# A change to a kernel

A Trainium2 kernel in raw Bass. Each change is traced through the code before it is run; then its result is given, and at the end why.

## The inputs

The reference program's inputs, by name, type and shape:

~~~text
x: float32 [128, 64, 128]
ctx_1024: float32 [128, 64, 128]
mask_1x1xSxS2_ik0: int32 [1, 1, 64, 64]
L0_attn_Wq: float32 [128, 128]
L0_attn_Wk: float32 [128, 128]
L0_attn_Wv: float32 [128, 128]
L0_attn_Wo: float32 [128, 128]
L0_xattn_Wq: float32 [128, 128]
L0_xattn_bq: float32 [128]
L0_xattn_Wk: float32 [128, 128]
L0_xattn_bk: float32 [128]
L0_xattn_Wv: float32 [128, 128]
L0_xattn_bv: float32 [128]
L0_xattn_Wo: float32 [128, 128]
L0_xattn_bo: float32 [128]
L0_ffn_gate_W: float32 [8, 128]
L0_ffn_gate_b: float32 [8]
L0_ffn_wi_W: float32 [512, 128]
L0_ffn_wi_b: float32 [512]
L0_ffn_wo_W: float32 [128, 512]
L0_ffn_wo_b: float32 [128]
L0_ffn_lora_A: float32 [8, 4, 128]
L0_ffn_lora_B: float32 [8, 512, 4]
L1_attn_Wq: float32 [128, 128]
L1_attn_bq: float32 [128]
L1_attn_Wk: float32 [128, 32]
L1_attn_bk: float32 [32]
L1_attn_Wv: float32 [128, 32]
L1_attn_bv: float32 [32]
L1_attn_Wc: float32 [32, 64]
L1_attn_We: float32 [64, 32]
L1_attn_Wo: float32 [128, 128]
L1_attn_bo: float32 [128]
L1_attn_gamma: float32 [128]
L1_attn_beta: float32 [128]
L1_xattn_Wq: float32 [128, 128]
L1_xattn_Wkv: float32 [256, 128]
L1_xattn_Wout: float32 [128, 128]
L1_xattn_lna_g: float32 [128]
L1_xattn_lna_b: float32 [128]
L1_xattn_lnb_g: float32 [8]
L1_xattn_lnb_b: float32 [8]
L1_xattn_Wqh: float32 [8, 8]
L1_xattn_bqh: float32 [8]
L1_xattn_Wkh: float32 [8, 8]
L1_xattn_bkh: float32 [8]
L1_xattn_Wvh: float32 [8, 8]
L1_xattn_bvh: float32 [8]
L1_xattn_theta: float32 []
L1_xattn_threshold: float32 []
L1_xattn_factor: float32 []
L1_xattn_temp: float32 []
L1_ffn_cn_w1: float32 [128, 128]
L1_ffn_cn_b1: float32 [128]
L1_ffn_cn_w2: float32 [128, 64]
L1_ffn_cn_b2: float32 [64]
L1_ffn_cn_w3: float32 [64, 32]
L1_ffn_cn_b3: float32 [32]
L1_ffn_cn_w4: float32 [32, 1]
L1_ffn_cn_b4: float32 [1]
L1_ffn_gc_w1: float32 [128, 64]
L1_ffn_gc_b1: float32 [64]
L1_ffn_gc_w2: float32 [64, 32]
L1_ffn_gc_b2: float32 [32]
L1_ffn_gc_w3: float32 [32, 1]
L1_ffn_gc_b3: float32 [1]
L1_ffn_adaptive_range: float32 [1]
L2_attn_m1_in_w: float32 [512, 128]
L2_attn_m1_conv_w: float32 [256, 4]
L2_attn_m1_conv_b: float32 [256]
L2_attn_m1_xproj_w: float32 [40, 256]
L2_attn_m1_dt_w: float32 [256, 8]
L2_attn_m1_dt_b: float32 [256]
L2_attn_m1_Alog: float32 [256, 16]
L2_attn_m1_D: float32 [256]
L2_attn_m1_out_w: float32 [128, 256]
L2_attn_m2_in_w: float32 [512, 128]
L2_attn_m2_conv_w: float32 [256, 4]
L2_attn_m2_conv_b: float32 [256]
L2_attn_m2_xproj_w: float32 [40, 256]
L2_attn_m2_dt_w: float32 [256, 8]
L2_attn_m2_dt_b: float32 [256]
L2_attn_m2_Alog: float32 [256, 16]
L2_attn_m2_D: float32 [256]
L2_attn_m2_out_w: float32 [128, 256]
L2_attn_norm_g: float32 [128]
L2_attn_norm_b: float32 [128]
L2_attn_ffn_g: float32 [128]
L2_attn_ffn_b: float32 [128]
L2_attn_ff1_w: float32 [512, 128]
L2_attn_ff1_b: float32 [512]
L2_attn_ff2_w: float32 [128, 512]
L2_attn_ff2_b: float32 [128]
L2_xattn_Wq: float32 [128, 512]
L2_xattn_Wk: float32 [128, 512]
L2_xattn_Wv: float32 [128, 512]
L2_xattn_Wo: float32 [512, 128]
L2_xattn_bo: float32 [128]
L2_ffn_w_router: float32 [128]
L2_ffn_W_qkv: float32 [384, 128]
L2_ffn_W_out: float32 [128, 128]
L2_ffn_g1: float32 [128]
L2_ffn_g2: float32 [128]
L2_ffn_W1: float32 [341, 128]
L2_ffn_W2: float32 [341, 128]
L2_ffn_W3: float32 [128, 341]
L3_attn_W_qkv: float32 [128, 4096]
L3_attn_W_out: float32 [2048, 128]
L3_xattn_wq_w: float32 [128, 128]
L3_xattn_wq_b: float32 [128]
L3_xattn_wk_w: float32 [128, 128]
L3_xattn_wk_b: float32 [128]
L3_xattn_wv_w: float32 [128, 128]
L3_xattn_wv_b: float32 [128]
L3_xattn_out_w: float32 [128, 128]
L3_xattn_out_b: float32 [128]
L3_ffn_router_w: float32 [128, 8]
L3_ffn_w1: float32 [8, 128, 256]
L3_ffn_w2: float32 [8, 256, 128]
~~~

## The kernel

This version passes the check below. Parts that the changes do not touch are left out, as marked.

~~~python
import math
from contextlib import ExitStack
import numpy as np
import concourse.bass as bass
from concourse import mybir
from concourse.alu_op_type import AluOpType as ALU
F32 = mybir.dt.float32
BF16 = mybir.dt.bfloat16
I32 = mybir.dt.int32
ACT = mybir.ActivationFunctionType
AX = mybir.AxisListType.X
P = 128
D = 128
S = 64
TPG = 4
GT = TPG * P
# ... lines 17 to 20 left out
        def sb(name, shape, dt=F32):
            return ctx.enter_context(nc.sbuf_tensor(name, shape, dt))
        self.nc, self.NG, self.NT = nc, groups, groups * TPG
        pad = self.NT + 2 * TPG
        self.X = sb("X", [P, pad, D])
        self.Y = sb("Y", [P, pad, D])
# ... lines 27 to 32 left out
        self.ident = sb("ident", [P, P])
# ... lines 34 to 42 left out
    def sb(self, name, shape, dt=F32):
        return self.ctx.enter_context(self.nc.sbuf_tensor(f"{self.name}_{name}", shape, dt))
    def ps(self, name, shape):
        return self.ctx.enter_context(self.nc.psum_tensor(f"{self.name}_{name}", shape, F32))
    def sem(self, name):
        self.sems.append(self.nc.alloc_semaphore(name=f"{self.name}_{name}"))
        return self.sems[-1]
def bc(ap, shape):
    return ap.to_broadcast(shape)
# ... lines 52 to 90 left out
    def __init__(self, C, sc, eps, second=None):
        self.C, self.eps, self.second = C, eps, second
        self.shifted, self.rooted = sc.sem("shifted_var"), sc.sem("rooted_var")
    def dve(self, dve):
        C, nc = self.C, self.C.nc
# ... lines 96 to 120 left out
        self.C, self.eps, self.mean_square = C, eps, mean_square
        self.shifted, self.rooted = sc.sem("shifted_var"), sc.sem("rooted_var")
    def dve(self, dve):
        C, nc = self.C, self.C.nc
# ... lines 125 to 142 left out
NH, HD = 16, 8
# ... lines 144 to 148 left out
def attn16_table(C, name, mode, W, kT_dram=None):
    nc = C.nc
    rope, mask, rank = mode == "rope", mode == "mask", mode == "rank"
# ... lines 152 to 155 left out
    with ExitStack() as ctx:
        sc = Scope(nc, ctx, name)
        sb, ps, sem = sc.sb, sc.ps, sc.sem
# ... lines 159 to 204 left out
        out_done, out_read, scaled, begun = sem("out_done"), sem("out_read"), sem("scaled"), sem("begun")
# ... lines 206 to 476 left out
        def _(pool):
# ... lines 478 to 492 left out
            def router_terms(w, par, first=False):
                at = bass.ds(w * UT, UT)
# ... lines 495 to 550 left out
        def _(dve):
# ... lines 552 to 611 left out
            def residual(w, i, u):
                dve.wait_ge(out_done, w + 1)
                rows_ = res[:, bass.ds(w * UT, UT), :]
# ... lines 615 to 693 left out
def attn16_linear(C, name, W):
# ... lines 695 to 699 left out
    with ExitStack() as ctx:
        sc = Scope(nc, ctx, name)
        sb, ps, sem = sc.sb, sc.ps, sc.sem
# ... lines 703 to 706 left out
        both, bv32w = sb("both", [32, D]), sb("bv32w", [32, P])
# ... lines 708 to 727 left out
        out_done, out_read, scaled, begun = sem("out_done"), sem("out_read"), sem("scaled"), sem("begun")
# ... lines 729 to 919 left out
        def _(dve):
# ... lines 921 to 954 left out
            def residual(w):
                dve.wait_ge(base_ready, w + 1)
                dve.wait_ge(out_done, w + 1)
                rows_ = C.Y[:, bass.ds(w * UT, UT), :]
# ... lines 959 to 991 left out
        self.C, self.nc, self.bank, self.src, self.scale, self.shift = C, C.nc, bank, src, scale, shift
# ... lines 993 to 1021 left out
def rows(t, i):
    return t[:, bass.ds(i * TPG, TPG), :]
PAIR = 2 * TPG
def affine_norm(C, name, gamma_d, beta_d):
    nc = C.nc
    with ExitStack() as ctx:
# ... lines 1028 to 1031 left out
        loaded, begun = sc.sem("loaded"), sc.sem("begun")
# ... lines 1033 to 1076 left out
def gated_ffn(C, name, W):
# ... lines 1078 to 1080 left out
    NF = len(chunks)
    with ExitStack() as ctx:
        sc = Scope(nc, ctx, name)
        sb, ps, sem = sc.sb, sc.ps, sc.sem
# ... lines 1085 to 1088 left out
        ps_j, ps_o = ps("ps_j", [P, GT]), ps("ps_o", [P, GT])
# ... lines 1090 to 1153 left out
NE = 8
# ... lines 1155 to 1166 left out
def lora_ffn(C, name, W):
    nc = C.nc
    F = W["wi"].shape[1]
    NF = F // P
    R = W["B"].shape[0] // NF
    RE = R // NE
    with ExitStack() as ctx:
        sc = Scope(nc, ctx, name)
        sb, ps, sem = sc.sb, sc.ps, sc.sem
# ... lines 1176 to 1180 left out
        low, lowT = sb("low", [P, TPG, NF, R]), sb("lowT", [P, GT])
        hid = sb("hid", [P, NF, GT])
        st, mv = sb("st", [P, TPG, 6]), sb("mv", [P, TPG, 2])
        ps_j, ps_o = ps("ps_j", [P, GT]), ps("ps_o", [P, GT])
# ... lines 1185 to 1190 left out
        begun = sem("begun")
# ... lines 1192 to 1271 left out
        def _(dve):
# ... lines 1273 to 1275 left out
            def front(j):
                for p in range(TPG):
                    n = j * TPG + p
                    last = nc.vector.tensor_scalar(xn[:, p, :], C.X[:, n, :], C.RS[:, bass.ds(n, 1)],
                                                   C.NM[:, bass.ds(n, 1)], ALU.mult, ALU.add)
                last.then_inc(xn_ready, 1)
# ... lines 1282 to 1306 left out
def topk_ffn(C, name, W):
    nc = C.nc
    F = W["w1"].shape[2]
    NF = F // P
    with ExitStack() as ctx:
        sc = Scope(nc, ctx, name)
        sb, ps, sem = sc.sb, sc.ps, sc.sem
        w1, w2, wr = sb("w1", [P, NE, F]), sb("w2", [P, NE, NF, D]), sb("wr", [P, NE])
        falling = sb("falling", [P, NE])
        prob, rest = sb("prob", [P, TPG, NE]), sb("rest", [P, TPG, NE])
# ... lines 1317 to 1322 left out
        ps_j = ps("ps_j", [P, GT])
# ... lines 1324 to 1433 left out
def attn64(C, name, W, groups_of_heads, q_per_kv, kT_dram=None):
# ... lines 1435 to 1443 left out
    START = [("q", n, 0) for n in range(NJ)] + [("k", n, 0) for n in range(NK)] + [("v", n, 0) for n in range(NV)]
    START += [("q", n, 1) for n in range(2)]
    HALF0 = len(START) // 2
    MID = PER // 2
    PAIRS_ = 2 * HG
    NX = 2 * PAIRS_
    with ExitStack() as ctx:
        sc = Scope(nc, ctx, name)
        sb, ps, sem = sc.sb, sc.ps, sc.sem
# ... lines 1453 to 1465 left out
        ps_out, ps_j = ps("ps_out", [P, TPG, D]), ps("ps_j", [P, GT])
        spare = [ps_j[:], ps_o[:, 0, :], ps_o[:, 1, :], ps_t[:, 0, :], ps_t[:, 1, :]]
        bank = [ps_j[:]] + [ps_o[:, n, :] for n in range(MID - 1)] + [ps_j[:]] + [ps_t[:, n, :] for n in range(MID - 1)]
# ... lines 1469 to 1475 left out
        out_done, out_read, begun, scaled_rows = sem("out_done"), sem("out_read"), sem("begun"), sem("scaled_rows")
# ... lines 1477 to 1513 left out
        def _(pe):
# ... lines 1515 to 1517 left out
            def project(kind, n, g, hg, par, gpar, to):
                if kind == "q":
                    last = nc.tensor.matmul(to, wq[:, hg * NJ + n, :], xnT[:, gpar, :], start=True, stop=True)
                elif kind == "k":
                    last = nc.tensor.matmul(to, wk[:, hg * NK + n, :], kvb[:, gpar, :], start=True, stop=True)
                else:
                    for q in range(VSEQ):
                        for half in range(2):
                            last = nc.tensor.matmul(
                                to[HW * half:HW * half + HW, q * NK * HW:(q + 1) * NK * HW],
                                kvb[:, gpar, (n * VSEQ + q) * S:(n * VSEQ + q + 1) * S],
                                wv[:, half, hg * NK * HW:(hg + 1) * NK * HW], start=True, stop=True)
                last.then_inc(proj_done, 1)
            def chunk(i, s, k):
                kind, n, ahead = chunks(s)[k]
# ... lines 1533 to 1660 left out
        def take_chunk(eng, copy, scaled, x, s, k):
            kind, n, ahead = chunks(s)[k]
            eng.wait_ge(proj_done, chunk_count(x, k))
            take(eng, copy, scaled, kind, n, (s // 2 + ahead) % 2, bank[k]).then_inc(taken[k % 2], 1)
        def take_start(eng, copy, scaled, odd):
            for n in range(odd, len(START), 2):
                kind, m, pp = START[n]
# ... lines 1668 to 1670 left out
        def _(act):
# ... lines 1672 to 1684 left out
            def probs_copy(x):
                act.wait_ge(pT_done, x + 1)
                nc.scalar.activation(pT[:].rearrange("p t j q -> p t (j q)"), ps_t[:], ACT.Copy).then_inc(pT_ready, 1)
# ... lines 1688 to 1690 left out
            def output_copy(x):
                act.wait_ge(oT_done, x + 1)
                nc.scalar.activation(oT[:].rearrange("p t j q -> p t (j q)"), ps_o[:], ACT.Copy).then_inc(oT_ready, 1)
# ... lines 1694 to 1728 left out
        def _(pool):
            def divide(x, par):
                pool.wait_ge(summed, x + 1)
                pool.sem_inc(begun, 1)
# ... lines 1733 to 1738 left out
        def _(dve):
# ... lines 1740 to 1744 left out
            def shift(x, s):
                out = s1[:, s % 2, :, :, :]
                raw = ps_s[:].rearrange("p a (t j k) -> p t a j k", t=UT, k=S)
                halves = out.rearrange("p t (j a) k -> p t a j k", a=2)
                most = mx[:].rearrange("p t (j a) -> p t a j", a=2)
                dve.wait_ge(scores_done, x + 1)
                if not cross:
# ... lines 1752 to 1759 left out
                    nc.vector.tensor_tensor(out, out, bc(mx[:].unsqueeze(3), [P, UT, UH, S]),
                                            ALU.subtract).then_inc(shifted, 1)
# ... lines 1762 to 1806 left out
def coupled_ffn(C, name, W):
    nc = C.nc
    NSET, NPAIR = 4, C.NG // 2
    PT, PC = 2 * TPG, 2 * GT
# ... lines 1811 to 1814 left out
    with ExitStack() as ctx:
        sc = Scope(nc, ctx, name)
        sb, ps, sem = sc.sb, sc.ps, sc.sem
# ... lines 1818 to 1821 left out
        perm, reach, pick = sb("perm", [P, P]), sb("reach", [P, 1]), sb("pick", [P, 2])
# ... lines 1823 to 1829 left out
        bank = ps("bank", [P, NSET, 2, GT])
# ... lines 1831 to 1844 left out
        first = [j // NSET * STEPS + OFFSET[j % NSET] for j in range(NPAIR)]
# ... lines 1846 to 1852 left out
        def _(sp):
            for to, of in loads:
                sp.dma_start(to, of).then_inc(loaded, 16)
        @block.tensor
        def _(pe):
# ... lines 1858 to 1865 left out
            def global_layer(n, to, w, of):
                pe.wait_ge(g_act, n)
                nc.tensor.matmul(to, w, of, start=True, stop=True).then_inc(g_done, 1)
# ... lines 1869 to 1936 left out
        def _(act):
# ... lines 1938 to 1940 left out
            def enter(q, r):
                act.wait_ge(xT_done[q], r + 1)
                nc.scalar.activation(cur[:, q, :], bank[:, q, :, :].rearrange("p e n -> p (e n)"), ACT.Copy).then_inc(cur_ready[q], 1)
            def layer(q, done, l):
                act.wait_ge(l_done[q], done + 1)
                both = bank[:, q, :, :].rearrange("p e n -> p (e n)")
# ... lines 1947 to 1956 left out
            nc.scalar.activation(mean[:], bank[:, NSET - 1, 0, 0:NSEQ], ACT.Copy).then_inc(g_act, 1)
            for t in slots:
# ... lines 1959 to 1964 left out
                if t == 0:
                    act.wait_ge(g_done, 2)
                    nc.scalar.activation(gh0[:], bank[0:S, NSET - 1, 1, 0:NSEQ], ACT.Gelu, bias=gb0[:, 0:1]).then_inc(g_act, 1)
                if t == 1:
                    act.wait_ge(g_done, 3)
                    nc.scalar.activation(gh1[:], bank[0:32, NSET - 1, 0, 0:NSEQ], ACT.Gelu, bias=gb1[:, 0:1]).then_inc(g_act, 1)
                if t == 2:
                    act.wait_ge(g_done, 4)
                    nc.scalar.activation(gain[:], bank[:, NSET - 1, 1, 0:NSEQ], ACT.Tanh, scale=0.5, bias=gb2[:, 0:1]).then_inc(g_act, 1)
        @block.gpsimd
        def _(pool):
            pool.wait_ge(prepared, 1)
            for j in range(NPAIR):
                at = slice(j * PT, (j + 1) * PT)
# ... lines 1979 to 1985 left out
        def _(dve):
# ... lines 1987 to 2010 left out
            def leave(j, q, r):
                dve.wait_ge(back_done[q], r + 1)
                to = C.X[:, j * PT:(j + 1) * PT, :]
                tensor(to, bank[:, q, :, :].rearrange("p e (t d) -> p (e t) d", d=D), to, ALU.add).then_inc(back_read[q], 1)
# ... lines 2015 to 2020 left out
            for t in slots:
                for j, n in steps(t):
# ... lines 2023 to 2027 left out
                    elif n and l == 4:
                        update(q, r, c)
                if t == 2:
                    dve.wait_ge(g_act, 4)
                    ts(gain[:], gain[:], reach7[:, 0:1], 0.1, ALU.mult, ALU.add)
                    dve.drain()
# ... lines 2034 to 2054 stand in the diff
        hT = sb("hT", [P, SPG, PADW])
# ... lines 2056 to 2064 stand in the diff
        ps_dA, ps_C, ps_y = ps("ps_dA", [P, 3, GT]), ps("ps_C", [P, GT]), ps("ps_y", [P, NHF, GT])
        ps_j, ps_k = ps("ps_j", [P, GT]), ps("ps_k", [P, GT])
        bank = (ps_j, ps_k)
# ... lines 2068 to 2080 stand in the diff
        block = ctx.enter_context(nc.Block())
        loads = [(g, "g"), (be, "be"), (in_w, "in_w"), (taps, "taps"), (conv_b, "conv_b"), (xp, "xp"),
                 (dt_b, "dt_b"), (A, "A"), (Dp, "D"), (out_w, "out_w"), (pick_row, "pick_row")]
        if not first:
            loads.append((flip, "flip"))
        n_loaded = 16 * (len(loads) + 1)
        rank_rows = slice(32, 32 + DTR)
        both = [P, NHF, GT]
        @block.sync
        def _(sp):
# ... lines 2091 to 2113 stand in the diff
            nc.gpsimd.memset(hT[:], 0.0).then_inc(prepared, 1)
            nc.gpsimd.memset(dBx[:], 0.0).then_inc(dBx_ready, FREE_STATES)
            pool.drain()
            def hold():
                pool.sem_inc(begun, 1)
            def multiply(to, one, other):
                return nc.gpsimd.tensor_tensor(to, one, other, ALU.mult)
            def state(j, s, par, in_prologue=False):
                slot = s // CHUNK % SLOTS
                if s % CHUNK == 0:
                    pool.wait_ge(B_loaded[slot], j * 32 + (s // FREE_STATES * 16 + 16))
# ... lines 2125 to 2131 stand in the diff
                    pool.wait_ge(ln_ready, j + 1)
                    hold()
                    nc.gpsimd.tensor_tensor(dt[:, par, :, :], x[:], ln[:], ALU.add)
                elif s == 12:
                    pool.wait_ge(excess, j + 1)
                    hold()
                    nc.gpsimd.tensor_tensor(v[:], v[:], e[:], ALU.add)
                    pool.drain()
                elif s == 13:
                    multiply(v[:], v[:], r[:])
                    pool.drain()
                elif s == 14:
# ... lines 2144 to 2150 stand in the diff
            for s in range(AHEAD):
                state(0, s, 0, True)
            with pool.Fori(0, C.NG // 2) as pair:
                for par in range(2):
                    i = pair * 2 + par
                    for s in range(AHEAD, NS):
# ... lines 2157 to 2161 left out
        def _(pe):
            pe.wait_ge(loaded, n_loaded)
            pe.wait_ge(prepared, n_prepared)
            def turn(j):
                pe.wait_ge(xn_ready, j + 1)
                for p in range(TPG):
                    to = ps_j[:, p * P:(p + 1) * P]
                    if first:
                        last = nc.tensor.transpose(to, xn[:, p, :], C.ident[:])
# ... lines 2171 to 2179 stand in the diff
                if step == 1:
                    last.then_inc(xs_done, 1)
            def gate(j, m):
                pe.wait_ge(x_ready, j + 1)
                nc.tensor.matmul(bank[m][:], in_w[:, DI + m * P:DI + (m + 1) * P], hT[:, :, NTAP - 1:], start=True,
                                 stop=True).then_inc(z_done, 1)
# ... lines 2186 to 2220 stand in the diff
                elif s == 7:
# ... lines 2222 to 2262 stand in the diff
        def _(act):
            if first:
                scales.act(act)
            act.wait_ge(loaded, n_loaded)
            nc.scalar.activation(A[:], A[:], ACT.Exp).then_inc(a_ready, 1)
            act.wait_ge(prepared, n_prepared)
            seqs = lambda t: t.rearrange("p (s n) -> p s n", n=S)[:, :, 1:]
            def exponentials():
                nc.scalar.preload_act_table_set("natural_log_exp_and_others")
# ... lines 2272 to 2283 left out
            def copy_rows(j):
                act.wait_ge(xT_done, j + 1)
                nc.scalar.activation(hT[:, :, NTAP - 1:], ps_j[:].rearrange("p (s n) -> p s n", n=S), ACT.Identity,
                                     scale=g[:, 0:1], bias=be[:, 0:1]).then_inc(hT_ready, 1)
            def state(j, s, par):
                for m in range(NHF):
                    h = 2 * s + m
                    back = 3 if h >= 2 else 2
# ... lines 2292 to 2358 stand in the diff
                    for s in range(AHEAD, NS):
                        state(i, s, par)
# ... lines 2361 to 2370 stand in the diff
                scales.dve(dve)
            nc.vector.memset(mark[:, 0:1], 0.0).then_inc(scaled, 1)
            dve.wait_ge(loaded, n_loaded)
            for k in range(NTAP):
# ... lines 2375 to 2381 stand in the diff
            nc.vector.memset(mark[:, 3:4], 0.0).then_inc(yc_ready, FREE_ROWS)
# ... lines 2383 to 2414 stand in the diff
                    weigh(0, s - 1, False)
            with dve.Fori(0, C.NG // 2) as pair:
                for par in range(2):
                    i = pair * 2 + par
# ... lines 2419 to 2425 stand in the diff
                    dve.wait_ge(y_added, i * NS + NS)
                    nc.vector.tensor_tensor(q[:], sz[:, par, :, :], ps_y[:], ALU.mult).then_inc(y_ready, 1)
                    weigh(i + 1, 0)
                    scan(i + 1, 2)
                    weigh(i + 1, 1)
# ... lines 2431 to 2437 stand in the diff
    nc = C.nc
    with ExitStack() as ctx:
        sc = Scope(nc, ctx, name)
# ... lines 2441 to 2469 left out
def gelu_ffn(C, name, W):
    nc = C.nc
    F = W["w1"].shape[1]
    NF = F // P
    with ExitStack() as ctx:
        sc = Scope(nc, ctx, name)
        sb, ps, sem = sc.sb, sc.ps, sc.sem
# ... lines 2477 to 2480 left out
        ps_j, ps_o, ps_h = ps("ps_j", [P, GT]), ps("ps_o", [P, GT]), ps("ps_h", [P, NF, GT])
# ... lines 2482 to 2490 left out
        def _(sp):
            for to, of in loads:
                sp.dma_start(to, of).then_inc(loaded, 16)
# ... lines 2494 to 2540 left out
FT = 16
# ... lines 2542 to 2548 left out
def focus_block(C, name, ctx_rows, W):
    nc = C.nc
    with ExitStack() as ctx:
        sc = Scope(nc, ctx, name)
        sb, ps, sem = sc.sb, sc.ps, sc.sem
# ... lines 2554 to 2601 left out
        sums_in, summed, y_ready, y_done, y_read, x_ready = (
            sem(n) for n in ("sums_in", "summed", "y_ready", "y_done", "y_read", "x_ready"))
        begun = sem("begun")
# ... lines 2605 to 2624 left out
        def _(sp):
            for r in range(4):
                for b in range(2):
                    at = (2 * r + b) * FT
                    sp.dma_start(xr[at:at + FT, :, :], C.X[S * b:S * b + FT, r:C.NT:4, :]).then_inc(rows_in[0], 16)
# ... lines 2630 to 2635 left out
            for r in range(4):
                for b in range(2):
                    at = (2 * r + b) * FT
                    sp.dma_start(C.X[S * b:S * b + FT, r:C.NT:4, :], xr[at:at + FT, :, :]).then_inc(returned, 16)
                    sp.dma_start(C.MV[S * b:S * b + FT, r:C.NT:4, :], mv[at:at + FT, 0, :, :]).then_inc(returned, 16)
            sp.wait_ge(returned, 256)
        @block.tensor
        def _(pe):
# ... lines 2644 to 2678 left out
            def project(ph, n):
                j, it, ch = job(ph, n)
                if it:
                    pe.wait_ge(cur_added, before(ph, n - ph["chunks"] + 1))
                    pe.wait_ge(kv_taken, j - ph["chunks"] + 1)
                elif ph["first"]:
                    pe.wait_ge(e_cur, 16 + ch * 2 + 2)
                    pe.wait_ge(e_vals, 8 + ch + 1)
                else:
                    pe.wait_ge(e_cur, 2 * ch + 2)
                    pe.wait_ge(e_vals, ch + 1)
                nc.tensor.matmul(ps_a[:, 0, :], centred_q[:], cur[ch], start=True, stop=True)
                nc.tensor.matmul(ps_a[:, 1, :], centred_k[:], keys[ch], start=True, stop=True).then_inc(qk_done, 1)
# ... lines 2692 to 2711 left out
            def scores(ph, n):
                j, _, _ = job(ph, n)
                pe.wait_ge(qk_ready, j + 1)
                for t in range(4):
                    for g in range(4):
                        pair = 4 * t + g
# ... lines 2718 to 2851 left out
        def _(act):
# ... lines 2853 to 2970 left out
            def values_y(i):
                if i % 2:
                    act.wait_ge(e_v_done, 8 + (i + 1) // 2)
                    nc.scalar.activation(vals[:, i // 2, :], ps_t[:, 1, :], ACT.Copy).then_inc(e_vals, 1)
# ... lines 2975 to 2983 left out
        def _(pool):
            nc.gpsimd.memset(vbd[:], 0.0).then_inc(prepared, 1)
            pool.wait_ge(loaded, n_loaded)
            pool.sem_inc(begun, 1)
            def rotated(n, to, ring):
                pool.wait_ge(e_read, n + 1)
                pool.sem_inc(begun, 1)
# ... lines 2991 to 2995 left out
            def squares(ph, n):
                j, _, _ = job(ph, n)
                pool.wait_ge(qk_taken, j + 1)
                pool.sem_inc(begun, 1)
                if j:
                    pool.wait_ge(var_done, j)
                    pool.sem_inc(begun, 1)
                nc.gpsimd.tensor_tensor(square[:], qk[:, j % 3, :, :], qk[:, j % 3, :, :], ALU.mult).then_inc(squared, 1)
            def scale_rows(ph, n):
                j, _, _ = job(ph, n)
                pool.wait_ge(spread_ready, j + 1)
                pool.sem_inc(begun, 1)
                nc.gpsimd.tensor_tensor(qk[:, j % 3, :, :], qk[:, j % 3, :, :], spread[:], ALU.mult).then_inc(normed, 1)
            def update(ph, n):
# ... lines 3010 to 3013 left out
                pool.sem_inc(begun, 1)
                nc.gpsimd.tensor_tensor(cur[ch], cur[ch], got[it][:, ch, :], ALU.add).then_inc(cur_added, 1)
                if it == 1:
                    x = changes(ph, n)
                    if x >= 2:
                        pool.wait_ge(change_read, x - 1)
                        pool.sem_inc(begun, 1)
                    nc.gpsimd.tensor_tensor(change[x % 2], got[1][:, ch, :], got[0][:, ch, :], ALU.subtract).then_inc(changed, 1)
# ... lines 3022 to 3038 left out
        def _(dve):
# ... lines 3040 to 3127 left out
            def shift(ph, n):
# ... lines 3129 to 3135 left out
                tt(wide(s1[:, j % 2, :, :]), wide(ps_s[:]), bc(mx[:].unsqueeze(3), [P, RG, 4 * HR, 32]),
                   ALU.subtract).then_inc(scores_read, 1)
# ... lines 3138 to 3228 left out
            for c in range(FCHUNKS):
                chosen(c, 0).then_inc(y_ready, 1)
# ... lines 3231 to 3252 left out
def constants():
# ... lines 3254 to 3277 left out
    bias = np.where(rel <= 0, slopes.astype(np.float32)[:, None, None] * rel, np.float32(-BIG))
    bias = bias.reshape(4, 2, 2, 2, S, S).transpose(0, 2, 1, 3, 4, 5).reshape(32, S, S)
    c["table_a3"] = twice(bias).reshape(P, 4, UH, S)
    perm = np.zeros((P, P), np.float32)
    quarter = np.arange(D // 4)
    for to, of, sign in ((0, 2, 1), (1, 3, -1), (2, 0, -1), (3, 1, 1)):
# ... lines 3284 to 3292 stand in the diff
    base = (200.0 * (10.0 ** (mel / 2595.0) - 1.0) / 1000.0).astype(np.float32)
    c["base"] = base[np.arange(P) % HD // 2].reshape(P, 1)
    head = np.kron(np.eye(NH), np.ones((HD, HD)))
    c["centre"] = (np.eye(P) - head / HD).astype(np.float32)
    c["mean8"] = (head / HD).astype(np.float32)
# ... lines 3298 to 3307 left out
def layouts(v):
# ... lines 3309 to 3370 left out
    halves = lambda x: np.ascontiguousarray(x.reshape(NHF, P, -1).transpose(1, 0, 2))
    for d in ("m1", "m2"):
        m = lambda n: v[f"L2_attn_{d}_{n}"]
        a[d + "_in_w"] = np.ascontiguousarray(m("in_w").T)
        a[d + "_taps"] = np.ascontiguousarray(np.broadcast_to(m("conv_w").T[None], (P, NTAP, DI)))
# ... lines 3376 to 3384 stand in the diff
    a["m3_b1"], a["m3_b2"] = np.ascontiguousarray(v["L2_attn_ff1_b"].reshape(-1, P).T), row("L2_attn_ff2_b")
    a["m3_g"], a["m3_be"] = col("L2_attn_ffn_g"), col("L2_attn_ffn_b")
    a["ctx"] = v["ctx_1024"]
# ... lines 3388 to 3405 left out
def pick(A, prefix, /, **names):
    return {k: A[n if n in A else prefix + n][:] for k, n in names.items()}
def blocks(C, A):
# ... lines 3409 to 3424 left out
    def l1_xattn():
# ... lines 3426 to 3428 left out
        focus_block(C, "x1", A["ctx"], pick(A, "x1_", **{n: n for n in names}))
    def l1_ffn():
        names = [f"{k}{n}" for k, m in (("w", 4), ("b", 4), ("gw", 3), ("gb", 3)) for n in range(m)]
        coupled_ffn(C, "f1", pick(A, "f1_", perm="perm", reach="reach", pick="pick_mean", **{n: n for n in names}))
# ... lines 3433 to 3440 stand in the diff
        attn64(C, "c2", pick(A, "c2_", wq="wq", wk="wk", wv="wv", wo="wo", bo="bo"), 1, 1, A["ctxT"])
    def l3_attn():
        attn64(C, "a3", pick(A, "a3_", wq="wq", wk="wk", wv="wv", wo="wo", table="table_a3"), 4, 2)
    def l3_xattn():
        attn16_table(C, "c3", "mask", pick(A, "c3_", bq="bq", bk="bk", bv="bv", bo="bo", table="table3", mask="mask",
# ... lines 3446 to 3449 left out
        C = Core(nc, ctx, groups)
# ... lines 3451 to 3455 left out
def kernel(**inputs):
# ... lines 3457 to 3461 left out
    A = {k[3:]: nc.dram_tensor(k, a.shape, mybir.dt.from_np(a.dtype), kind="ExternalInput").ap() for k, a in arrays.items()}
# ... lines 3463 to 3467 left out
~~~

## The check

Each version is built for the chip and then run in the instruction-level simulator with its race detector on. The run must end, and the outputs must be finite and agree with the reference within bounds. A version can fail by a data race, a semaphore race, a deadlock, NaN or inf, wrong values, a read of memory that it has not written, or a refusal by the build. The simulator fills memory that was never written with NaN and refuses most reads of bytes that still belong to an earlier tile. The race detector takes semaphore waits and drains, with what follows from them, as order. Queue order serves between TensorE's matmuls and transposes, except in the row-tile case below; on another engine it does not order a compute instruction's write after an earlier compute instruction's read, whatever the distance. It also counts as data races, when nothing orders them, two engines on one PSUM bank and 32-partition quadrant, reads included; two matmuls from different row tiles of one tiling mode into one bank and quadrant; and two Pool instructions in which different Q7 cores both read or both write the same 16 partitions, the cores being counted from each operand's start partition. A wait on an engine's compute instruction covers its earlier compute instructions. Most reads of SBUF or PSUM bytes last written under another tensor's name are refused, padding included.

## Change 1, to the kernel above

~~~diff
--- before.py
+++ after.py
@@ -2034,21 +2034,25 @@
 DI, NS, NTAP, DTR = 256, 16, 4, 8
 NHF = DI // P
 PADW = S + NTAP - 1
-def mamba(C, name, W, first, B_rows):
+def mamba(C, name, W, first, BC_rows, part_rows):
     nc = C.nc
     AHEAD = 3
     SLOTS, CHUNK, BX, HS = 4, 2, 4, 4
+    POOL_WEIGHS = ()
+    DVE_WEIGHS = [s for s in range(NS) if s not in POOL_WEIGHS]
+    NDW, NPW = len(DVE_WEIGHS), len(POOL_WEIGHS)
+    SKIPPED, SPLIT, PIECE = 6, 8, NS * GT // P
     FREE_HALVES, FREE_STATES, FREE_ROWS = 3, SLOTS * CHUNK, 1
     with ExitStack() as ctx:
         sc = Scope(nc, ctx, name)
         sb, ps, sem = sc.sb, sc.ps, sc.sem
         g, be = sb("g", [P, 1]), sb("be", [P, 1])
         in_w, taps = sb("in_w", [P, 2 * DI]), sb("taps", [P, NTAP, DI])
-        conv_b, xp = sb("conv_b", [P, NHF]), sb("xp", [P, NHF, P])
+        conv_b, xp = sb("conv_b", [P, NHF]), sb("xp", [P, NHF, 64])
         dt_w, dt_b = sb("dt_w", [P, DI]), sb("dt_b", [P, NHF])
         A, Dp = sb("A", [P, NHF, NS]), sb("Dp", [P, NHF])
         diagD, out_w = sb("diagD", [P, NHF, P]), sb("out_w", [P, NHF, D])
-        pick_row = sb("pick_row", [P, 2 * NS])
+        pick_row = sb("pick_row", [P, NS])
         sel = sb("sel", [P, NS, P], BF16)
         flip = sb("flip", [P, P])
         xn, mark = sb("xn", [P, TPG, D]), sb("mark", [P, 4])
@@ -2056,9 +2060,10 @@
         xs, sz = sb("xs", [P, 2, NHF, GT]), sb("sz", [P, 2, NHF, GT])
         low = sb("low", [P, GT])
         parts = sb("parts", [P, 2, GT], BF16)
+        piece, rest, split = sb("piece", [P, PIECE]), sb("rest", [P, PIECE]), sb("split", [P, 3, PIECE], BF16)
         x, e, r, v, ln = (sb(n, [P, NHF, GT]) for n in ("x", "e", "r", "v", "ln"))
         q = e
-        dt, dtx = sb("dt", [P, 2, NHF, GT]), sb("dtx", [P, 2, NHF, GT])
+        dt, dtx = sb("dt", [P, 2, NHF, GT]), sb("dtx", [P, NHF, GT])
         Bs = sb("Bs", [P, SLOTS, CHUNK, GT])
         dBx = sb("dBx", [P, BX, NHF, GT])
         hs, yc = sb("hs", [P, HS, NHF, GT]), sb("yc", [P, 2, NHF, GT])
@@ -2068,13 +2073,15 @@
         loaded, prepared, a_ready = sem("loaded"), sem("prepared"), sem("a_ready")
         xn_ready, xT_done, hT_ready = sem("xn_ready"), sem("xT_done"), sem("hT_ready")
         xs_done, z_done, xs_ready, z_ready = sem("xs_done"), sem("z_done"), sem("xs_ready"), sem("z_ready")
-        dbl_done, high_ready, parts_ready = sem("dbl_done"), sem("high_ready"), sem("parts_ready")
+        dbl_done, piece_loaded, split_ready = sem("dbl_done"), sem("piece_loaded"), sem("split_ready")
+        split_stored, parts_loaded, Cs_loaded = sem("split_stored"), sem("parts_loaded"), sem("Cs_loaded")
         dt_done, x_ready, excess, Y_ready = sem("dt_done"), sem("x_ready"), sem("excess"), sem("Y_ready")
         ln_ready = sem("ln_ready")
         dt_ready = sem("dt_ready")
-        B_low, B_stored, dBx_ready, C_done = sem("B_low"), sem("B_stored"), sem("dBx_ready"), sem("C_done")
+        rows_low, rows_stored, dBx_ready, C_done = sem("rows_low"), sem("rows_stored"), sem("dBx_ready"), sem("C_done")
         B_loaded = [sem(f"B_loaded{n}") for n in range(SLOTS)]
         decay, scanned, yc_ready, y_added = sem("decay"), sem("scanned"), sem("yc_ready"), sem("y_added")
+        hs_weighed = sem("hs_weighed")
         y_ready, out_done, out_read = sem("y_ready"), sem("out_done"), sem("out_read")
         begun, scaled = sem("begun"), sem("scaled")
         scales = NormScales(C, sc, 1e-5, 1e-5) if first else None
@@ -2091,23 +2098,33 @@
             for to, k in loads:
                 sp.dma_start(to[:], W[k]).then_inc(loaded, 16)
             sp.dma_start(dt_w[rank_rows, :], W["dt_w"]).then_inc(loaded, 16)
-            def store_B(j, par):
-                sp.wait_ge(B_low, j + 1)
-                sp.dma_start(B_rows[par], low[0:NS, :]).then_inc(B_stored, 16)
-                sp.wait_ge(B_stored, j * 16 + 16)
+            def store_rows(j, par):
+                sp.wait_ge(rows_low, j + 1)
+                sp.dma_start(BC_rows[par], low[0:2 * NS, :]).then_inc(rows_stored, 16)
+                sp.wait_ge(rows_stored, j * 16 + 16)
                 sp.sem_inc(begun, 1)
+                sp.dma_start(piece[:], BC_rows[par, NS:2 * NS, :].rearrange("s (q t) -> (s q) t", t=PIECE)).then_inc(piece_loaded, 16)
+            def load_parts(j, par):
+                sp.wait_ge(split_ready, j + 1)
+                sp.dma_start(part_rows[par].rearrange("k (p t) -> p k t", t=PIECE), split[:]).then_inc(split_stored, 16)
+                sp.wait_ge(split_stored, j * 16 + 16)
+                sp.sem_inc(begun, 1)
+                sp.dma_start(parts[0:3 * NS, par, :], part_rows[par].rearrange("k (s t) -> (k s) t", t=GT)).then_inc(parts_loaded, 16)
             def spread_B(j, par, c):
                 sp.wait_ge(dBx_ready, j * NS + CHUNK * c + CHUNK)
-                rows_ = B_rows[par, CHUNK * c:CHUNK * c + CHUNK, :]
+                rows_ = BC_rows[par, CHUNK * c:CHUNK * c + CHUNK, :]
                 sp.dma_start(Bs[:, c % SLOTS, :, :], bc(rows_.unsqueeze(0), [P, CHUNK, GT])).then_inc(B_loaded[c % SLOTS], 16)
             with sp.Fori(0, C.NG // 2) as pair:
                 for par in range(2):
-                    store_B(pair * 2 + par, par)
+                    store_rows(pair * 2 + par, par)
                     for c in range(NS // CHUNK):
+                        if c == 2:
+                            load_parts(pair * 2 + par, par)
                         spread_B(pair * 2 + par, par, c)
-            store_B(C.NG, 0)
+            store_rows(C.NG, 0)
             for c in range((AHEAD + CHUNK - 1) // CHUNK):
                 spread_B(C.NG, 0, c)
+            load_parts(C.NG, 0)
         n_prepared = 2
         @block.gpsimd
         def _(pool):
@@ -2125,7 +2142,7 @@
                 if s >= BX or not in_prologue:
                     pool.wait_ge(scanned, j * (2 * NS) + (2 * s - 2 * BX + 2 + FREE_HALVES))
                 hold()
-                multiply(dBx[:, s % BX, :, :], dtx[:, par, :, :],
+                multiply(dBx[:, s % BX, :, :], dtx[:],
                          bc(Bs[:, slot, s % CHUNK, :].unsqueeze(1), both)).then_inc(dBx_ready, 1)
             def front(j, s, par):
                 if s == 11:
@@ -2144,7 +2161,8 @@
                     nc.gpsimd.tensor_tensor(dt[:, par, :, :], dt[:, par, :, :], v[:], ALU.add).then_inc(dt_ready, 1)
                     pool.drain()
                 elif s == 15:
-                    multiply(dtx[:, par, :, :], dt[:, par, :, :], xs[:, par, :, :])
+                    pool.drain()
+                    multiply(dtx[:], dt[:, par, :, :], xs[:, par, :, :])
                     pool.drain()
             for s in range(11, 16):
                 front(0, s, 0)
@@ -2171,9 +2189,11 @@
                     else:
                         last = nc.tensor.matmul(to, xn[:, p, :], flip[:], start=True, stop=True)
                 last.then_inc(xT_done, 1)
-            def convolve(j, m, step):
+            def convolve(j, m, step, behind=True):
                 if m == 0 and step == 0:
                     pe.wait_ge(hT_ready, j + 1)
+                if m == 1 and step == 0 and behind:
+                    pe.wait_ge(z_ready, j * NHF)
                 for k in (2 * step, 2 * step + 1):
                     last = nc.tensor.matmul(bank[m][:], taps[:, k, m * P:(m + 1) * P], hT[:, :, k:k + S],
                                             start=k == 0, stop=k == NTAP - 1)
@@ -2186,35 +2206,49 @@
             def low_products(j, par):
                 pe.wait_ge(xs_ready, j * NHF + 2)
                 for m in range(NHF):
-                    last = nc.tensor.matmul(ps_j[:], xp[:, m, :], xs[:, par, m, :], start=m == 0, stop=m == NHF - 1)
+                    last = nc.tensor.matmul(ps_k[0:64, :], xp[:, m, :], xs[:, par, m, :], start=m == 0, stop=m == NHF - 1)
                 last.then_inc(dbl_done, 1)
             def step_sizes(j, in_loop):
-                pe.wait_ge(parts_ready, j + 1)
+                pe.wait_ge(rows_low, j + 1)
                 if in_loop:
                     pe.wait_ge(out_read, j)
                 for m in range(NHF):
                     last = nc.tensor.matmul(bank[m][:], dt_w[rank_rows, m * P:(m + 1) * P], low[rank_rows, :], start=True,
                                             stop=True)
                 last.then_inc(dt_done, 1)
-            def spread_C(s, par):
-                nc.tensor.matmul(ps_C[:], sel[:, s, :], parts[:, par, :], start=True, stop=True).then_inc(C_done, 1)
+            def spread_C(j, s, par):
+                if s == 0:
+                    pe.wait_ge(parts_loaded, j * 16 + 16)
+                nc.tensor.matmul(ps_C[:], sel[0:3 * NS, s, :], parts[0:3 * NS, par, :], start=True, stop=True).then_inc(C_done, 1)
             def skip(par):
                 for m in range(NHF):
                     nc.tensor.matmul(ps_y[:, m, :], diagD[:, m, :], xs[:, par, m, :], start=False, stop=False)
             def project(i):
                 pe.wait_ge(y_ready, i + 2)
-                pe.wait_ge(xs_ready, i * NHF + 6)
+                pe.wait_ge(xs_ready, i * NHF + 5)
                 for p in range(TPG):
                     for m in range(NHF):
-                        last = nc.tensor.matmul(ps_k[:, p * D:(p + 1) * D], q[:, m, p * P:(p + 1) * P], out_w[:, m, :],
+                        last = nc.tensor.matmul(ps_j[:, p * D:(p + 1) * D], q[:, m, p * P:(p + 1) * P], out_w[:, m, :],
                                                 start=m == 0, stop=m == NHF - 1)
                 last.then_inc(out_done, 1)
-            def add_state(s):
+            def add(of, s):
                 for m in range(NHF):
-                    last = nc.tensor.matmul(ps_y[:, m, :], C.ident[:], yc[:, s % 2, m, :], start=s == 0, stop=s == NS - 1)
+                    last = nc.tensor.matmul(ps_y[:, m, :], C.ident[:], of[:, m, :], start=s == 0, stop=s == NS - 1)
                 last.then_inc(y_added, 1)
+            def step(j, s, par, between=None):
+                rank = DVE_WEIGHS.index(s)
+                pe.wait_ge(yc_ready, j * NDW + (rank + 1 + FREE_ROWS))
+                if rank + 1 < NDW:
+                    spread_C(j, DVE_WEIGHS[rank + 1], par)
+                else:
+                    spread_C(j + 1, 0, 1 - par)
+                if between is not None:
+                    between()
+                add(yc[:, rank % 2, :, :], s)
             def front(j, s, par, in_loop):
-                if s == 1:
+                if s == 0:
+                    convolve(j, 1, 1)
+                elif s == 2:
                     low_products(j, par)
                 elif s == 4:
                     step_sizes(j, in_loop)
@@ -2222,41 +2256,31 @@
                     gate(j, 0)
                     gate(j, 1)
                 elif s == 10:
-                    pe.wait_ge(z_ready, j * NHF + 2)
+                    pe.wait_ge(z_ready, j * NHF + 1)
                     turn(j + 1)
-                elif 11 <= s < 15:
-                    convolve(j + 1, (s - 11) // 2, (s - 11) % 2)
+                elif 12 <= s < 15:
+                    convolve(j + 1, (s - 12) // 2, (s - 12) % 2)
             turn(0)
             for m in range(NHF):
-                for step in range(2):
-                    convolve(0, m, step)
-            for s in range(NS):
+                for half in range(2):
+                    convolve(0, m, half, False)
+            for s in range(1, NS):
                 front(0, s, 0, False)
-            spread_C(0, 0)
+            spread_C(0, 0, 0)
             for s in range(AHEAD):
                 front(1, s, 1, False)
-                pe.wait_ge(yc_ready, s + 1 + FREE_ROWS)
-                spread_C(s + 1, 0)
-                add_state(s)
+                step(0, s, 0)
             with pe.Fori(0, C.NG // 2) as pair:
                 for par in range(2):
                     i = pair * 2 + par
                     for s in range(AHEAD, NS):
-                        to = (s + 1) % NS
-                        its = par if to == s + 1 else 1 - par
                         front(i + 1, s, 1 - par, True)
-                        if s == 6:
+                        if s == SKIPPED:
                             skip(par)
-                        pe.wait_ge(yc_ready, i * NS + (s + 1 + FREE_ROWS))
-                        spread_C(to, its)
-                        add_state(s)
+                        step(i, s, par)
                     for s in range(AHEAD):
                         front(i + 2, s, par, True)
-                        pe.wait_ge(yc_ready, i * NS + (NS + s + 1 + FREE_ROWS))
-                        spread_C(s + 1, 1 - par)
-                        if s == 0:
-                            project(i)
-                        add_state(s)
+                        step(i + 1, s, 1 - par, (lambda: project(i)) if s == 0 else None)
             for m in range(NHF):
                 nc.tensor.matmul(ps_y[:, m, :], C.ident[:], yc[:, (AHEAD - 1) % 2, m, :], start=False, stop=True)
         @block.scalar
@@ -2292,67 +2316,72 @@
                     act.wait_ge(scanned, j * (2 * NS) + (h - back + 1 + FREE_HALVES))
                     nc.scalar.activation(seqs(ps_dA[:, h % 3, :]), seqs(dt[:, par, m, :]), ACT.Exp,
                                          scale=A[:, m, s:s + 1]).then_inc(decay, 1)
-            def activate(j, par, in_loop):
-                if in_loop:
-                    act.wait_ge(y_added, j * NS - 2 * NS + 7)
-                for m in range(NHF):
-                    act.wait_ge(xs_done, j * NHF + m + 1)
-                    nc.scalar.activation(xs[:, par, m, :], bank[m][:], ACT.Silu,
-                                         bias=conv_b[:, m:m + 1]).then_inc(xs_ready, 1)
+            def activate(j, m, par, in_loop):
+                if m == 0 and in_loop:
+                    act.wait_ge(y_added, j * NS - 2 * NS + (SKIPPED + 1))
+                act.wait_ge(xs_done, j * NHF + m + 1)
+                nc.scalar.activation(xs[:, par, m, :], bank[m][:], ACT.Silu, bias=conv_b[:, m:m + 1]).then_inc(xs_ready, 1)
+                exponentials()
+            def gate(j, m, par, in_loop):
+                if m == 0 and in_loop:
+                    act.wait_ge(y_ready, j)
+                act.wait_ge(z_done, j * NHF + m + 1)
+                nc.scalar.activation(sz[:, par, m, :], bank[m][:], ACT.Silu).then_inc(z_ready, 1)
+                exponentials()
             def front(j, s, par, in_loop):
-                if s == 3:
-                    act.wait_ge(dbl_done, j + 1)
-                    if in_loop:
-                        act.wait_ge(B_stored, j * 16)
-                    nc.scalar.activation(low[0:64, :], ps_j[0:64, :], ACT.Copy).then_inc(B_low, 1)
-                    nc.scalar.activation(parts[:, par, :], ps_j[:], ACT.Copy).then_inc(high_ready, 1)
+                if s == 0:
+                    activate(j, 0, par, in_loop)
+                elif s == 3:
+                    activate(j, 1, par, in_loop)
                 elif s == 4 and in_loop:
                     act.wait_ge(xT_done, j + 1)
                     normalise(j + 1)
-                elif s == 6:
+                elif s == 5:
+                    act.wait_ge(dbl_done, j + 1)
+                    if in_loop:
+                        act.wait_ge(rows_stored, j * 16)
+                    nc.scalar.activation(low[0:64, :], ps_k[0:64, :], ACT.Copy).then_inc(rows_low, 1)
+                elif s == 7:
                     act.wait_ge(dt_done, j + 1)
                     for m in range(NHF):
                         nc.scalar.activation(e[:, m, :], bank[m][:], ACT.Abs, bias=dt_b[:, m:m + 1])
-                elif s == 7:
+                elif s == 8:
                     act.drain()
                     for m in range(NHF):
                         last = nc.scalar.activation(x[:, m, :], bank[m][:], ACT.Relu, bias=dt_b[:, m:m + 1])
                     last.then_inc(x_ready, 1)
                     nc.scalar.activation(e[:], e[:], ACT.Exp, scale=-1.0)
-                elif s == 8:
+                elif s == 9:
                     act.drain()
                     nc.scalar.activation(v[:], e[:], ACT.Identity, bias=1.0)
                     act.drain()
                     nc.scalar.activation(ln[:], v[:], ACT.Ln).then_inc(ln_ready, 1)
                 elif s == 10:
-                    if in_loop:
-                        act.wait_ge(y_ready, j)
-                    for m in range(NHF):
-                        act.wait_ge(z_done, j * NHF + m + 1)
-                        nc.scalar.activation(sz[:, par, m, :], bank[m][:], ACT.Silu).then_inc(z_ready, 1)
-                    exponentials()
-                elif s == 9:
                     act.drain()
                     nc.scalar.activation(v[:], v[:], ACT.Identity, scale=-1.0, bias=1.0)
                     nc.scalar.activation(r[:], ln[:], ACT.Exp, scale=-1.0).then_inc(excess, 1)
-                elif s == 12:
+                elif s == 11:
+                    gate(j, 0, par, in_loop)
+                elif s == 13:
                     copy_rows(j + 1)
-                elif s == 14 and first and in_loop:
+                elif s == 14:
+                    gate(j, 1, par, in_loop)
+                elif s == 15 and first and in_loop:
                     first_norm(j - 1)
             act.wait_ge(scaled, 1)
             normalise(0)
             act.wait_ge(xT_done, 1)
             normalise(1)
             copy_rows(0)
-            activate(0, 0, False)
-            exponentials()
-            for s in range(AHEAD, NS):
+            activate(0, 0, 0, False)
+            activate(0, 1, 0, False)
+            for s in range(AHEAD + 1, NS):
                 front(0, s, 0, False)
             act.wait_ge(dt_ready, 1)
-            for s in range(AHEAD):
+            state(0, 0, 0)
+            front(1, 0, 1, False)
+            for s in range(1, AHEAD):
                 state(0, s, 0)
-            activate(1, 1, False)
-            exponentials()
             with act.Fori(0, C.NG // 2) as pair:
                 for par in range(2):
                     i = pair * 2 + par
@@ -2361,10 +2390,10 @@
                         front(i + 1, s, 1 - par, True)
                     act.wait_ge(dt_ready, i + 2)
                     state(i + 1, 0, 1 - par)
-                    activate(i + 2, par, True)
-                    exponentials()
+                    front(i + 2, 0, par, True)
                     for s in range(1, AHEAD):
                         state(i + 1, s, 1 - par)
+            front(C.NG + 1, AHEAD, 1, True)
         @block.vector
         def _(dve):
             if first:
@@ -2375,7 +2404,7 @@
                 nc.vector.tensor_tensor(taps[:, k, :], taps[:, k, :], in_w[:, 0:DI], ALU.mult)
             for m in range(NHF):
                 nc.vector.tensor_scalar(diagD[:, m, :], C.ident[:], Dp[:, m:m + 1], None, ALU.mult)
-            nc.vector.tensor_copy(sel[:], bc(pick_row[:, NS:].unsqueeze(2), [P, NS, P]))
+            nc.vector.tensor_copy(sel[:], bc(pick_row[:].unsqueeze(2), [P, NS, P]))
             nc.vector.memset(mark[:, 1:2], 0.0).then_inc(out_read, 1)
             nc.vector.memset(mark[:, 2:3], 0.0).then_inc(y_ready, 1)
             nc.vector.memset(ps_dA[:], 0.0).then_inc(scanned, FREE_HALVES)
@@ -2383,32 +2412,38 @@
             dve.wait_ge(a_ready, 1)
             nc.vector.tensor_scalar(A[:], A[:], -1.0, None, ALU.mult).then_inc(prepared, 1)
             dve.drain()
-            def front(j, s, par):
-                if s == 3:
-                    dve.wait_ge(high_ready, j + 1)
-                    nc.vector.tensor_tensor(low[64:128, :], ps_j[64:128, :], parts[64:128, par, :], ALU.subtract)
-                    dve.drain()
-                    nc.vector.tensor_copy(parts[64:128, par, :], low[64:128, :])
-                    dve.drain()
-                    nc.vector.tensor_tensor(low[96:128, :], low[96:128, :], parts[96:128, par, :], ALU.subtract)
-                    dve.drain()
-                    nc.vector.tensor_copy(parts[96:128, par, :], low[96:128, :]).then_inc(parts_ready, 1)
+            def split_rows(j):
+                dve.wait_ge(piece_loaded, j * 16 + 16)
+                nc.vector.tensor_copy(split[:, 0, :], piece[:])
+                dve.drain()
+                nc.vector.tensor_tensor(rest[:], piece[:], split[:, 0, :], ALU.subtract)
+                dve.drain()
+                nc.vector.tensor_copy(split[:, 1, :], rest[:])
+                dve.drain()
+                nc.vector.tensor_tensor(rest[:], rest[:], split[:, 1, :], ALU.subtract)
+                dve.drain()
+                nc.vector.tensor_copy(split[:, 2, :], rest[:]).then_inc(split_ready, 1)
             def scan(j, s, in_prologue=False):
                 if s >= HS or not in_prologue:
-                    dve.wait_ge(yc_ready, j * NS + (s - HS + 1 + FREE_ROWS))
+                    weighed = (s - HS) % NS
+                    back = 1 if s < HS else 0
+                    dve.wait_ge(yc_ready, j * NDW + (weighed + 1 - back * NDW + FREE_ROWS))
                 dve.wait_ge(dBx_ready, j * NS + (s + 1 + FREE_STATES))
                 for m in range(NHF):
                     dve.wait_ge(decay, j * (2 * NS) + (2 * s + m + 1))
                     nc.vector.tensor_tensor_scan(hs[:, s % HS, m, :], ps_dA[:, (2 * s + m) % 3, :], dBx[:, s % BX, m, :], 0.0,
                                                  ALU.mult, ALU.add).then_inc(scanned, 1)
             def weigh(j, s, wait_free=True):
+                if s in POOL_WEIGHS:
+                    return
+                rank = DVE_WEIGHS.index(s)
                 dve.wait_ge(scanned, j * (2 * NS) + (2 * s + NHF + FREE_HALVES))
                 if wait_free:
-                    dve.wait_ge(y_added, j * NS + (s - 1))
-                dve.wait_ge(C_done, j * NS + (s + 1))
-                nc.vector.tensor_tensor(yc[:, s % 2, :, :], hs[:, s % HS, :, :], bc(ps_C[:].unsqueeze(1), both),
+                    dve.wait_ge(y_added, j * NS + (DVE_WEIGHS[rank - 2] + 1 - (NS if rank < 2 else 0)))
+                dve.wait_ge(C_done, j * NDW + (rank + 1))
+                nc.vector.tensor_tensor(yc[:, rank % 2, :, :], hs[:, s % HS, :, :], bc(ps_C[:].unsqueeze(1), both),
                                         ALU.mult).then_inc(yc_ready, 1)
-            front(0, 3, 0)
+            split_rows(0)
             for s in range(AHEAD):
                 scan(0, s, True)
                 if s:
@@ -2419,7 +2454,8 @@
                     for s in range(AHEAD, NS):
                         scan(i, s)
                         weigh(i, s - 1)
-                        front(i + 1, s, 1 - par)
+                        if s == SPLIT:
+                            split_rows(i + 1)
                     scan(i + 1, 0)
                     weigh(i, NS - 1)
                     scan(i + 1, 1)
@@ -2431,7 +2467,7 @@
                     dve.wait_ge(out_done, i + 1)
                     if first:
                         dve.wait_ge(Y_ready, i + 1)
-                    nc.vector.tensor_tensor(rows(C.Y, i), ps_k[:].rearrange("p (t d) -> p t d", d=D), rows(C.Y, i),
+                    nc.vector.tensor_tensor(rows(C.Y, i), ps_j[:].rearrange("p (t d) -> p t d", d=D), rows(C.Y, i),
                                             ALU.add).then_inc(out_read, 1)
             weigh(C.NG, AHEAD - 1)
 def mamba_join(C, name):
@@ -3284,9 +3320,9 @@
         perm[of * 32 + quarter, to * 32 + quarter] = sign
     c["perm"] = perm
     c["pick_mean"] = (row[:, None] // S == np.arange(2)[None, :]).astype(np.float32) / S
-    pick_row = np.zeros((P, 2 * NS), np.float32)
-    for part in (0, 64, 96):
-        pick_row[part + np.arange(2 * NS), np.arange(2 * NS)] = 1
+    pick_row = np.zeros((P, NS), np.float32)
+    for part in range(3):
+        pick_row[part * NS + np.arange(NS), np.arange(NS)] = 1
     c["pick_row"] = pick_row
     c["flip"] = np.kron(np.eye(2, dtype=np.float32), np.eye(S, dtype=np.float32)[::-1]).astype(np.float32)
     mel = np.linspace(0.0, 2595.0 * np.log10(1.0 + 4000.0 / 200.0), PAIRS)
@@ -3376,9 +3412,8 @@
         a[d + "_conv_b"], a[d + "_dt_b"], a[d + "_D"] = (halves(m(n))[:, :, 0].copy() for n in ("conv_b", "dt_b", "D"))
         low = np.zeros((DI, P), np.float32)
         low[:, 32:32 + DTR] = m("xproj_w")[:DTR].T
-        for at in (0, 64, 96):
-            low[:, at:at + 2 * NS] = m("xproj_w")[DTR:].T
-        a[d + "_xp"], a[d + "_out_w"] = halves(low), halves(m("out_w").T)
+        low[:, 0:2 * NS] = m("xproj_w")[DTR:].T
+        a[d + "_xp"], a[d + "_out_w"] = halves(low[:, :64]), halves(m("out_w").T)
         a[d + "_dt_w"], a[d + "_A"] = np.ascontiguousarray(m("dt_w").T), halves(m("Alog"))
         a[d + "_g"], a[d + "_be"] = col("L2_attn_norm_g"), col("L2_attn_norm_b")
     a["m3_w1"], a["m3_w2"] = t("L2_attn_ff1_w"), t("L2_attn_ff2_w")
@@ -3433,8 +3468,9 @@
     def l2_attn():
         names = ("in_w", "taps", "conv_b", "xp", "dt_w", "dt_b", "A", "D", "out_w", "pick_row", "flip", "g", "be")
         for d in ("m1", "m2"):
-            B_rows = C.nc.dram_tensor(d + "_B_rows", (2, NS, GT), F32, kind="Internal").ap()
-            mamba(C, d, pick(A, d + "_", **{n: n for n in names}), d == "m1", B_rows)
+            BC_rows = C.nc.dram_tensor(d + "_BC_rows", (2, 2 * NS, GT), F32, kind="Internal").ap()
+            part_rows = C.nc.dram_tensor(d + "_part_rows", (2, 3, NS * GT), BF16, kind="Internal").ap()
+            mamba(C, d, pick(A, d + "_", **{n: n for n in names}), d == "m1", BC_rows, part_rows)
         mamba_join(C, "mj")
         gelu_ffn(C, "m3", pick(A, "m3_", w1="w1", w2="w2", b1="b1", b2="b2", g="g", be="be"))
     def l2_xattn():
~~~

### Trace

1. Hunks in order.
- Constants: `POOL_WEIGHS = ()`, so `NDW` = 16, rank equals s, `PIECE` = 64.
- Buffers: `xp` shrinks to 64 columns, `pick_row` to 16, `dtx` becomes single; `piece`, `rest`, `split` are new.
- Semaphores: `piece_loaded`, `split_ready`, `split_stored`, `parts_loaded`, `rows_low`, `rows_stored`, plus unused `Cs_loaded`, `hs_weighed`.
- SP: `store_rows`, `load_parts` through DRAM.
- Pool: `dtx[:]`, an added drain.
- PE: `low_products` writes `ps_k[0:64]`, `project` writes `ps_j`, convolve is respread, waits change.
- ACT: `activate` and `gate` are split per half, front steps shift.
- DVE: `split_rows` replaces `front`; the output add reads `ps_j`.
- Host: `pick_row`, `xp`, DRAM tensors.

2. Shapes. `BC_rows[par, 16:32]` is [16,512]; with t=64, q=8, it gives 128 rows of 64, matching `piece`. `split` [128,3,64] goes to `part_rows[par]` [3,8192], element p*64+t. Read back as `(k s) t`, partition k*16+s holds row s of part k, 48 partitions. `pick_row[part*16+n, n] = 1` selects exactly those, and the matmul uses `sel[0:48]` with `parts[0:48]`, both bf16. The three parts of C sum in fp32. `low[0:64]` is written whole by ACT; 0:32 and 32:40 are what is read. No unwritten read is visible. Space: `dtx` gives back 4096 bytes and `xp` 512 against 896 added.

3. SP hazards. Can DMA j overwrite `piece` while DVE reads j-1? `load_parts(j-1)` waits `split_ready` ≥ j before `store_rows(j)`. Can `split_rows(j)` overwrite `split` while its store j-1 reads? DVE waits `piece_loaded`, issued after SP waited `split_stored` for j-1. `parts[par]` and `part_rows[par]` for j-2: `split_ready` j+1 follows `weigh(j-1, 7)`, hence PE's `parts_loaded` waits for j-2 and j-1 and all spreads of j-2. `BC_rows[par]`: the spread c=7 of j-1 waits `dBx_ready` (j-1)*16+16, 8 of them free, so all dBx of j-2, and the B loads they waited for, are over. `low` is guarded by `rows_stored` j*16, and rows 32:40 by `dbl_done` coming after `step_sizes(j-1)` on PE.

4. `split_rows` on DVE. Copy, drain, subtract, drain, copy, drain, subtract, drain, copy. Each read after write has a drain. On the next call, the write to `rest` follows the drain after the first copy, which covers the old read of `rest`; `split[:, 0]` and `split[:, 1]` were last read before drains. Closed inside the function.

5. `ps_k` chain. `convolve(j,1,0)` at s=14 waits `z_ready` j*2, the read of the previous group's gate 1. Nothing writes `ps_k` until `convolve(j,1,1)` at s=0, so the accumulation survives. `low_products` waits `xs_ready` 2j+2; `step_sizes` waits `rows_low` j+1, the read of `ps_k[0:64]`; gate waits `x_ready`, on the last Relu and so after Abs. Every write has its read in front.

6. `ps_j` chain. Gate 0 is read, then `turn(j+1)` waits `z_ready` 2j+1. `copy_rows` reads, and `hT_ready` guards `convolve(j+1,0,0)`. `activate(i+2,0)` is `xs_ready` number 2i+5, which `project(i)` awaits (i=0: 5, after two for group 0 and two for group 1). The output is read by DVE; `step_sizes(i+2)` waits `out_read` i+2, that is the initial 1 plus i+1. Right.

7. `hT`: `copy_rows(j+1)` waits `xT_done`, after both gates of j on PE. `xs[par]`: `activate(i+2,0)` waits `y_added` 16i+7, covering `skip` at s=6; the m=1 half follows on the same queue. `sz[par]`: `y_ready` j covers group j-2. DVE's read of `sz` rests on the PE wait for `z_ready` in convolve, then `y_added`. `q`=`e`: Abs waits `dt_done`, after `project` on PE.

8. Deadlock, PE waiting on later ACT steps. PE s=2 needs `activate(j,1)` at ACT s=3: that needs `state(.,3)`, whose h=7 needs scan 2 half 0; DVE runs `scan(2)` before `weigh(1)`, already passed by `step(.,1)`. PE s=4 needs ACT s=5: `state(5)` needs scan 4, and step 3 was passed only after `weigh(3)`, after `scan(4)`. The same holds for 7 against 8, 10 against 11 and 12 against 13; 14 needs ACT 14, easier. Closed.

9. Deadlock through SP. DVE at s=8 waits for `piece_loaded` of i+1. SP must first pass spread (i,7): `dBx_ready` 16i+16, i.e. 8 states; `dBx(i,7)` needs scans through state 3. Then `rows_low` i+2 comes from ACT s=5. Fine. `step(i,15)` needs `parts_loaded` i+1, after spread (i+1,1), which needs 12 states of i; these need only scans through 7. First trip: `load_parts(0)` waits `split_rows(0)`, which waits only `store_rows(0)`. Last: after the loop SP does `store_rows(NG)`, two spreads and `load_parts(NG)`, giving the `spread_C(NG,0)` that `step(NG-1,15)` needs.

10. Ends. ACT prologue: both activates of group 0, front from 4, `front(1,0)` reading `xs_done` 3 from PE's `front(0,13)`. The tail `front(NG+1, 3)` supplies `xs_ready` for the last `low_products(NG+1)`; its `xs_done` comes from `front(NG+1,0)`. Balanced.

11. DVE counts. `scan(j,3)`: weighed 15, back 1, wait 16j+1, so `weigh(j-1,15)` is done. s=4 waits 16j+2. `weigh` rank 0: `y_added` 16j-1; rank 2: 16j+1, as before. ACT e/v/ln steps keep their drains: Abs, drain, Exp, drain, v, drain, Ln, drain, v.

12. Single `dtx`. `front(i+1,15)` overwrites what `state(i,s)` reads, so `state(i,15)` must precede it; the drain orders the Pool accesses. The Pool loop body lines are left out; the ACT and dve loops place the state first. No printed line shows a fault. `first_norm` at s=15 is also left out, but `Y_ready` is needed only after the group's end.

13. Weighing. No fault is found on printed lines. The riskiest new access is `project` into `ps_j`, closed by `pe.wait_ge(xs_ready, i * NHF + 5)` and `out_read`; next is single-buffered `dtx`, closed by the added `pool.drain()` provided the unseen loop puts state first. The version is expected to pass.

Verdict before the run: it passes the check (chance of passing: 80 in 100).

### Result

The version passed the check. It also gave the right result on a Trainium2 chip.

## Why change 1 passed

A near version deadlocked:

~~~text
DeadlockException: Deadlock detected!
simulate(): machine quiescent with 13 timeline(s) still parked — deadlock:
  The program has branches, so an instruction said to be still to come may never run.
  Core 0: PE is stuck at I-17872 (Matmult, kernel.py:2209): m1_xs_ready (Sem108) is 35 and must be >= 36. Everything found on this core that adds to it has run; ACT I-18560 (Activation, kernel.py:2323) is the last in program order.
[cut]
~~~

From that version to this one:

~~~diff
--- before.py
+++ after.py
@@ -2394,4 +2394,5 @@
                     for s in range(1, AHEAD):
                         state(i + 1, s, 1 - par)
+            front(C.NG + 1, AHEAD, 1, True)
         @block.vector
         def _(dve):
~~~

The split of `activate` into halves is where this most easily breaks. The PE loop always ends a trip with `front(i + 2, s, par, True)` for s up to 2, and `s == 2` now runs `low_products`, which does `pe.wait_ge(xs_ready, j * NHF + 2)`. The ACT loop gives the second half of a group one pass of the `par` loop later, at `s == 3`, through `front(i + 1, s, 1 - par, True)`.

Count `xs_ready` from the code. The prologue gives 2 for group 0 and 1 for group 1. Each pass for one group i, two to a `Fori` trip, gives 2: the second half of i+1 and the first half of i+2. The message's "must be >= 36" fits j = 17, so C.NG = 16, and 3 + 32 = 35. The added `front(C.NG + 1, AHEAD, 1, True)` reaches `activate(17, 1)` because AHEAD is 3, and makes it 36. Its own wait, `xs_done` at 36, is met by `convolve(17, 1, 1)`, which PE issues at s = 0, before the wait.

The near version differs by that line only, and stopped with `m1_xs_ready` at 35, with every increment found already run. The rule is that a wait needs as many increments as its threshold, work beyond the last group included. It comes from the code's counts and the message.

The trace in hindsight. Step 10 decided it: "The tail `front(NG+1, 3)` supplies `xs_ready` for the last `low_products(NG+1)`", with its `xs_done` from PE's s = 0. Recounted, 35 without the tail and 36 with it. Step 13 named `project` into `ps_j` as the riskiest access; the near run shows the tail to be just as critical.

Step 12 rested on the left-out Pool loop body for the order of `state` and `front` around the single `dtx`, and on the left-out `first_norm`. The simulator pass settles both for the checker, and the chip run gave the right result.

To carry over. When a pipelined step is split so that one engine's half moves into the next trip, count the semaphore's increments against the largest wait after the last trip, including the consumer's run-ahead groups, and look for the tail call that makes them equal.
